# A change to a kernel

A Trainium2 kernel in raw Bass. Each change is traced through the code before it is run; then its result is given, and at the end why.

## The inputs

From the reference program:

~~~python
kernel_name = 'mk_prb_d1_jaxref_r8_f0dc4b'
~~~

The reference program's inputs, by name, type and shape:

~~~text
L0_attn_x: float32 [16, 256, 128]
L0_attn_in_proj_w: float32 [384, 128]
L0_attn_in_proj_b: float32 [384]
L0_attn_out_w: float32 [128, 128]
L0_attn_out_b: float32 [128]
L0_ffn_router_w: float32 [4, 128, 4]
L0_ffn_router_b: float32 [4, 4]
L0_ffn_ln_g: float32 [4, 4, 128]
L0_ffn_ln_b: float32 [4, 4, 128]
L0_ffn_w1: float32 [4, 4, 128, 512]
L0_ffn_b1: float32 [4, 4, 512]
L0_ffn_w2: float32 [4, 4, 512, 128]
L0_ffn_b2: float32 [4, 4, 128]
~~~

## The kernel

This version passes the check below. Parts that the changes do not touch are left out, as marked.

~~~python
import concourse.bass as bass
from concourse import mybir
from contextlib import ExitStack
def attention_and_experts_kernel(
    nc: bass.Bass,
    x_dram: bass.AP,
    in_proj_w: bass.AP,
    in_proj_b: bass.AP,
    out_w: bass.AP,
    out_b: bass.AP,
    router_w: bass.AP,
    router_b: bass.AP,
# ... lines 13 to 19 left out
):
# ... lines 21 to 26 left out
    B, S, D = x_dram.shape
    P = 128
    TB = S // P
    NT = B * TB
    L, E, _, F = w1_dram.shape
    FC = F // P
    GT = 4
    NG = NT // GT
    GN = GT * P
    EPS = 1e-5
# ... lines 37 to 39 left out
    SEL = TOP + 1
    CH = 4
    HC = NH // CH
    QC = HC * TOP
    SCALE = float(HD) ** -0.5
    HIGH = 0xFFFFF000
    K_TOP = 2
    LX = 2
    NX = LX * NG
    x_v = x_dram.rearrange("b (t p) h -> p (b t) h", p=P)
    out_v = out_dram.rearrange("b (t p) h -> p (b t) h", p=P)
    ctx = ExitStack()
    with ctx:
        def sb(name, shape, dt=fp32):
            return ctx.enter_context(nc.sbuf_tensor(name, shape, dt))
        def sem(name):
            return ctx.enter_context(nc.semaphore(name))
        x_in = sb("x_in", [P, NT, D])
        xn_all = sb("xn_all", [P, NT, D])
        state = sb("state", [P, NT, D])
        raw = sb("raw", [P, L * E * 2 * F])
        raw_v = raw[:].rearrange("p (l w e f) -> p l w e f", w=2, e=E, f=F)
        w1_raw = raw_v[:, :, 0]
        w2_raw = raw_v[:, :, 1]
        w1_hi = sb("w1_hi", [P, E, F], fp32r)
        w1_lo = sb("w1_lo", [P, E, F], fp32r)
        w1_gs = [sb(f"w1_g{i}", [P, F]) for i in range(2)]
        w2 = sb("w2", [P, E, FC, D])
        NB1 = L * E * FC
        COL_G, COL_B, COL_B1, COL_QKV = 0, L * E, 2 * L * E, 2 * L * E + NB1
# ... lines 70 to 76 stand in the diff
        rw_hi = sb("rw_hi", [P, LE1], fp32r)
        rw_lo = sb("rw_lo", [P, LE1], fp32r)
        rb = sb("rb", [P, LE1])
        rw_sum = sb("rw_sum", [P, LE1])
        b2 = sb("b2", [E, L + 1, D])
        proj = sb("proj", [P, 4, D])
# ... lines 83 to 88 stand in the diff
        slot = sb("slot", [P, SEL])
# ... lines 90 to 96 stand in the diff
        xT_lo = [sb(f"xT_lo{i}", [P, GN], fp32r) for i in range(2)]
        hid = [sb(f"hid{i}", [P, FC, GN]) for i in range(2)]
        stats = sb("stats", [P, GT, 6])
        mv = sb("mv", [P, GT, 2])
        ve = sb("ve", [P, GT])
        sd = sb("sd", [P, GT])
# ... lines 103 to 109 left out
        place = sb("place", [P, GT, E])
        chosen = sb("chosen", [P, GT, E])
        two = sb("two", [P, GT])
# ... lines 113 to 123 stand in the diff
        lane2 = sb("lane2", [P, GT, 2])
        mean = sb("mean", [P, GT])
        dev = sb("dev", [P, GT, D])
        q0 = sb("q0", [P, GT, D])
        q_hi = sb("q_hi", [P, GT, D])
# ... lines 129 to 133 left out
        var = sb("var", [P, GT])
        sqs = [sb(f"sqs{i}", [P, GT]) for i in range(7)]
        norm2 = sb("norm2", [P, GT])
# ... lines 137 to 142 left out
        root0 = sb("root0", [P, GT])
# ... lines 144 to 159 left out
        onehotT = [carve(S) for _ in range(2)]
# ... lines 161 to 164 left out
        mx = carve(CH)
# ... lines 166 to 171 left out
        ctxT = carve(SEL)
        res = carve(D)
        meanT = [carve(SEL) for _ in range(2)]
        bank = [ctx.enter_context(nc.psum_tensor(f"bank{i}", [P, GN], fp32)) for i in range(8)]
        h_ps = [bank[0], bank[1], bank[2], bank[0]]
        y_ps = bank[3:5]
        a_ps, t_ps, m_ps = bank[5], bank[6], bank[7]
        ld_x = [sem(f"ld_x{g}") for g in range(NG)]
        ld_rows = sem("ld_rows")
        ld_w1, ld_w2 = ([sem(f"ld_w{w}_{l}") for l in range(L)] for w in (1, 2))
        ld_proj, ld_small = sem("ld_proj"), sem("ld_small")
        pool_seq = sem("pool_seq")
        pool_const = sem("pool_const")
        pool_w2 = sem("pool_w2")
        pool_bias = sem("pool_bias")
        pool_alone = sem("pool_alone")
        pool_sd0 = sem("pool_sd0")
        pool_grp = sem("pool_grp")
        pool_sd = sem("pool_sd")
# ... lines 191 to 200 stand in the diff
        dve_xhat = sem("dve_xhat")
# ... lines 202 to 206 left out
        dve_y = sem("dve_y")
        dve_square = sem("dve_square")
        dve_xn = sem("dve_xn")
        pe_setup = sem("pe_setup")
        pe_b1 = sem("pe_b1")
# ... lines 212 to 215 left out
        pe_h = [sem(f"pe_h{f}") for f in range(FC)]
        pe_y = sem("pe_y")
        act_h = [sem(f"act_h{f}") for f in range(FC)]
        act_th = sem("act_th")
        act_seq = sem("act_seq")
        act_xn0 = sem("act_xn0")
# ... lines 222 to 225 left out
        act_kv = sem("act_kv")
        dve_onehot = sem("dve_onehot")
        pe_xq = sem("pe_xq")
# ... lines 229 to 239 left out
        dve_cx = sem("dve_cx")
# ... lines 241 to 244 left out
        dve_final = sem("dve_final")
        st_out = sem("st_out")
        class Own:
# ... lines 248 to 256 left out
            def wait(self, n=None):
                n = self.n if n is None else n
                if n > 0:
                    self.eng.wait_ge(self.s, n)
            def clear(self):
# ... lines 262 to 267 stand in the diff
            def load_x(g):
                sp.dma_start(x_in[:, g * GT:(g + 1) * GT, :],
                             x_v[:, g * GT:(g + 1) * GT, :]).then_inc(ld_x[g], 16)
            load_x(0)
            sp.dma_start(rows[COL_G:COL_B, :], ln_g.rearrange("l e h -> (l e) h")).then_inc(ld_rows, 16)
            sp.dma_start(rows[COL_B:COL_B1, :], ln_b.rearrange("l e h -> (l e) h")).then_inc(ld_rows, 16)
            sp.dma_start(rows[COL_B1:COL_QKV, :],
                         b1_dram.rearrange("l e (c p) -> (l e c) p", p=P)).then_inc(ld_rows, 16)
            sp.dma_start(rows[COL_QKV:NCOL, :],
# ... lines 277 to 292 stand in the diff
            act.dma_start(rw[:, 0:L * E], router_w.rearrange("l h e -> h l e")).then_inc(ld_small, 16)
            act.dma_start(rb[:, 0:L * E],
# ... lines 295 to 318 stand in the diff
            def keep_xbT(b2_):
                act.wait_ge(pe_row, b2_)
                nc.scalar.copy(xbT[:], t_ps[:, S:2 * S]).then_inc(act_xbT, 1)
            def keep_kv(b2_, s):
                act.wait_ge(pe_kv, b2_)
                nc.scalar.activation(kT[s][:], t_ps[:, 0:S], ACT.Identity,
                                     bias=cols[:, COL_QKV + 1:COL_QKV + 2])
                nc.scalar.copy(v[s][:].rearrange("p t h -> p (t h)"), t_ps[:, S:2 * S]).then_inc(act_kv, 1)
            def keep_res(b1):
                act.wait_ge(pe_res, b1)
                nc.scalar.copy(res[0:SEL, :], a_ps[0:SEL, 0:D]).then_inc(act_res, 1)
            def exponentials(b1):
                act.wait_ge(dve_mx, b1)
                for c in range(CH):
                    ins = nc.scalar.activation(
                        prob[0:QC, c, :], (a_ps, m_ps)[c // 2][0:QC, (c % 2) * S:(c % 2 + 1) * S], ACT.Exp,
                        bias=nmx[0:QC, c:c + 1], scale=SCALE, accum_out=den[0:QC, c:c + 1])
                ins.then_inc(act_exp, 1)
# ... lines 337 to 354 stand in the diff
                            act.wait_ge(pe_y, c[e])
                        act.wait_ge(pe_h[f], c[e])
                        nc.scalar.activation(
                            hid[e % 2][:, f, :], h_ps[f][:], ACT.Gelu,
                            bias=bias_l[:, e * FC + f:e * FC + f + 1],
                        ).then_inc(act_h[f], 1)
                    if attend and e == 0:
                        keep_xbT(b2_)
                        keep_res(b1)
                    if attend and e == 1:
# ... lines 365 to 383 stand in the diff
            own = Own(pool, pool_seq)
            def select(t, compare, fill, base, pattern, mult):
                return own(nc.gpsimd.affine_select(out=t, in_=t, compare_op=compare, fill=fill, base=base,
# ... lines 387 to 392 stand in the diff
            own(nc.gpsimd.memset(mean_col[:], 1.0 / S))
            own(nc.gpsimd.memset(top_row[:], 1.0))
            own(nc.gpsimd.memset(half[:], 0.5))
            own(nc.gpsimd.memset(rw[:, L * E:], 0.0))
            own(nc.gpsimd.memset(rb[:, L * E:], 0.0))
            own(nc.gpsimd.memset(b2[:, L, :], 0.0))
            own(nc.gpsimd.iota(slot[:], pattern=[[1, SEL]], base=0, channel_multiplier=0,
# ... lines 400 to 405 stand in the diff
            own(nc.gpsimd.memset(top_row[:, TOP:SEL], 0.0))
            own.wait()
# ... lines 408 to 419 stand in the diff
                nc.gpsimd.tensor_copy(xn_all[:, bass.ds(tile, GT), :], xn[:]).then_inc(pool_xn, 1)
            def take(tile, s):
# ... lines 422 to 434 stand in the diff
                nc.gpsimd.tensor_copy(state[:, bass.ds(tile, GT), :], grp[s][:]).then_inc(pool_store, 1)
            def bring(row, s):
                nc.gpsimd.tensor_copy(xb[s][:], xn_all[:, bass.ds(row * TB, TB), :])
# ... lines 438 to 505 stand in the diff
            own = Own(dve, dve_seq)
            def wide(t, n, m=D):
                return t.unsqueeze(2).to_broadcast([P, n, m])
            def exact_variance(tile):
                xg = x_in[:, bass.ds(tile, GT), :]
# ... lines 511 to 570 left out
            def exact_remainder():
                last = [None] * GT
# ... lines 573 to 580 left out
            def exact_quotient(g1):
# ... lines 582 to 586 left out
                dve.wait_ge(dve_xn, g1)
                k = own(V.tensor_tensor(rem[:], xn[:], xn[:], ALU.mult))
                own.wait(k)
                k = own(V.tensor_reduce(win[:], rem[:].rearrange("p t (w k) -> p t w k", w=4), X, ALU.add))
                own.wait(k)
                own(V.tensor_reduce(norm2[:], win[:], X, ALU.add), dve_square)
            def exact_norm(count, tile):
                dve.wait_ge(pool_root, count)
# ... lines 595 to 602 stand in the diff
                own(V.tensor_tensor(w1_lo[:, e], w1_g[:], w1_hi[:, e].bitcast(fp32), ALU.subtract), dve_w1)
            def group_stats(s, n2):
                dve.wait_ge(pool_grp, n2)
# ... lines 606 to 612 left out
            def normalise(s, n1, n2):
                dve.wait_ge(pool_sd, n2)
                own(V.reciprocal(rsd[:], sd[:]))
                own.wait()
                if n1 is not None:
                    dve.wait_ge(pe_xT, n1)
                for t in range(GT):
                    ins = V.tensor_scalar(xhat[:, t], grp[s][:, t], mv[:, t, 0:1], rsd[:, t:t + 1],
                                          ALU.subtract, ALU.mult)
                    own(ins, dve_xhat) if t == GT - 1 else own(ins)
            def split_xT(s, n2):
                dve.wait_ge(pe_xT, n2)
                own(V.tensor_copy(xT_hi[s][:], t_ps[:]))
                own.wait()
                own(V.tensor_tensor(xT_lo[s][:], t_ps[:], xT_hi[s][:].bitcast(fp32), ALU.subtract), dve_xT)
            def rank_experts(s, n2, col):
# ... lines 629 to 693 left out
            def keep_xq(b2_, s):
                dve.wait_ge(pe_xq, b2_)
                own(V.tensor_copy(xqT[:], t_ps[:, 0:SEL]))
                own(V.tensor_copy(meanT[s][:, TOP:SEL], t_ps[:, SEL:SEL + 1]))
                own(V.tensor_copy(onehotT[s][0:SEL, :], t_ps[0:SEL, P:P + S]), dve_xq)
            def spread_q(b2_, s):
                dve.wait_ge(pe_q, b2_)
                own(V.tensor_scalar(qT[:, 0:TOP], t_ps[:, 0:TOP], cols[:, COL_QKV:COL_QKV + 1], None, ALU.add))
                own.wait()
                own(V.tensor_tensor(qbd[s][:], qT[:, 0:TOP].unsqueeze(1).to_broadcast([P, NH, TOP]),
                                    heads[:], ALU.mult), dve_qbd)
# ... lines 705 to 721 left out
            def pick_heads(b1):
# ... lines 723 to 728 left out
                own(V.tensor_scalar(ctxT[:, 0:TOP], cx[:], cols[:, COL_QKV + 2:COL_QKV + 3], None,
                                    ALU.add), dve_cx)
            def add_attention(b1, tile):
                dve.wait_ge(pe_out, b1)
# ... lines 733 to 804 stand in the diff
                    maxima(b1)
                elif s == 0:
                    exact_root(n1)
# ... lines 808 to 863 stand in the diff
            pe.wait_ge(pool_const, 1)
            pe.wait_ge(ld_rows, 64)
            T.transpose(t_ps[:, 0:NCOL], rows[0:NCOL, :], ident[0:NCOL, 0:NCOL]).then_inc(pe_setup, 1)
            pe.wait_ge(ld_small, 64)
            T.matmul(y_ps[0][:, 0:LE1], ones[:], rw[:], start=True, stop=True).then_inc(pe_setup, 1)
            pe.wait_ge(dve_setup, 1)
            def transpose_x(n2, n1, b2_=None):
                pe.wait_ge(dve_xhat, n2)
                if n1 is not None:
                    pe.wait_ge(dve_xT, n1)
                if b2_ is not None:
                    pe.wait_ge(act_kv, b2_)
# ... lines 876 to 878 left out
            def route(s, n2, n1, col, b1=None):
# ... lines 880 to 891 left out
            def transpose_comb(s, n2):
                pe.wait_ge(dve_comb, n2)
                for t in range(GT):
                    ins = T.transpose(m_ps[0:E, t * P:(t + 1) * P], comb[s][:, t], ident[:])
                ins.then_inc(pe_combT, 1)
            def second_bias(n1, l):
                pe.wait_ge(pool_const, 1)
# ... lines 899 to 905 stand in the diff
                for f in range(FC):
                    if f == 0:
                        pe.wait_ge(act_h[FC - 1], c)
                    elif f == FC - 1:
                        pe.wait_ge(act_h[0], c1)
                    else:
                        pe.wait_ge(act_h[f], c)
# ... lines 913 to 915 left out
                    T.matmul(h_ps[f][:], lo, xT_hi[s][:], start=False, stop=True).then_inc(pe_h[f], 1)
            def outputs(e, c1, c2, w):
                pe.wait_ge(dve_y, c1)
                pe.wait_ge(pool_w2, w)
# ... lines 920 to 926 left out
            def row_first(b2_, s):
                pe.wait_ge(pool_row, b2_)
                for a in range(TB):
                    T.transpose(t_ps[:, a * P:(a + 1) * P], eb[s][:, a], ident[:])
                for a in range(TB):
                    ins = T.transpose(t_ps[:, S + a * P:S + (a + 1) * P], xb[s][:, a], ident[:])
                ins.then_inc(pe_row, 1)
            def row_kv(b2_):
                pe.wait_ge(act_xbT, b2_)
                pe.wait_ge(dve_onehot, b2_)
                T.matmul(t_ps[:, 0:S], projT[:, 1], xbT[:], start=True, stop=True)
                for a in range(TB):
                    ins = T.matmul(t_ps[:, S + a * D:S + (a + 1) * D], xbT[:, a * P:(a + 1) * P],
                                   projT[:, 2], start=True, stop=True)
                ins.then_inc(pe_kv, 1)
            def row_select(s):
                for a in range(TB):
                    T.transpose(t_ps[0:SEL, (1 + a) * P:(2 + a) * P], onehot[:, a], ident[:])
                for a in range(TB):
                    T.matmul(t_ps[:, 0:SEL], xb[s][:, a], onehot[:, a], start=(a == 0), stop=(a == TB - 1))
                for a in range(TB):
                    ins = T.matmul(t_ps[:, SEL:SEL + 1], xb[s][:, a], mean_col[:], start=(a == 0), stop=(a == TB - 1))
                ins.then_inc(pe_xq, 1)
            def row_q(b2_):
                pe.wait_ge(dve_xq, b2_)
                T.matmul(t_ps[:, 0:SEL], projT[:, 0], xqT[:], start=True, stop=True).then_inc(pe_q, 1)
# ... lines 953 to 959 left out
            def transpose_prob(b1):
                pe.wait_ge(dve_prob, b1)
                for a, ps in enumerate((a_ps, m_ps)):
                    for c in range(CH):
                        ins = T.transpose(ps[:, c * QC:(c + 1) * QC], prob[0:QC, c, a * P:(a + 1) * P],
                                          ident[0:QC, 0:QC])
                ins.then_inc(pe_pT, 1)
            def contexts(b1, s):
# ... lines 968 to 970 left out
                T.matmul(a_ps[:, 0:NH * TOP], v[s][:, 1], pT[:, 1], start=False, stop=True).then_inc(pe_cx, 1)
            def results(b1, s):
                T.matmul(a_ps[0:SEL, 0:D], meanT[s][:], ident[:], start=True, stop=False)
                T.matmul(a_ps[0:SEL, 0:D], top_row[:], ob[:], start=False, stop=False)
                T.matmul(a_ps[0:SEL, 0:D], ctxT[:], projT[:, 3], start=False, stop=True).then_inc(pe_res, 1)
            def spread_results(b1, s):
                pe.wait_ge(act_res, b1)
                for a in range(TB):
# ... lines 979 to 996 stand in the diff
                    pe.wait_ge(dve_qbd, b1)
                    row_first(b2_, 1 - s)
                    pe.wait_ge(dve_cx, b1)
# ... lines 1000 to 1005 left out
                if attend:
                    pe.wait_ge(dve_out, b1)
                    pe.wait_ge(dve_z, n1)
                    row_scores(s)
                    row_kv(b2_)
                hidden(s, 2, c[3], c[4], w[2])
                outputs(1, c[2], c[3], w[1])
# ... lines 1013 to 1055 stand in the diff
_INS = ["L0_attn_x", "L0_attn_in_proj_w", "L0_attn_in_proj_b", "L0_attn_out_w", "L0_attn_out_b",
        "L0_ffn_router_w", "L0_ffn_router_b", "L0_ffn_ln_g", "L0_ffn_ln_b", "L0_ffn_w1", "L0_ffn_b1",
# ... lines 1058 to 1074 left out
~~~

## The check

Each version is built for the chip and then run in the instruction-level simulator with its race detector on. The run must end, and the outputs must be finite and agree with the reference within bounds. A version can fail by a data race, a semaphore race, a deadlock, NaN or inf, wrong values, a read of memory that it has not written, or a refusal by the build. The simulator fills memory that was never written with NaN and refuses most reads of bytes that still belong to an earlier tile.

## Change 1, to the kernel above

~~~diff
--- before.py
+++ after.py
@@ -70,7 +70,9 @@
         NCOL = COL_QKV + 3
         rows = sb("rows", [P, P])
         cols = sb("cols", [P, NCOL])
-        bias1 = sb("bias1", [P, NB1])
+        ln_b_diag = sb("ln_b_diag", [P, L * E, L * E])
+        bias_rows = sb("bias_rows", [L * E, F])
+        bias1 = sb("bias1", [P, L * E, FC])
         bias_l = sb("bias_l", [P, E * FC])
         LE1 = (L + 1) * E
         rw = sb("rw", [P, LE1])
@@ -83,6 +85,7 @@
         projT = sb("projT", [P, 4, D])
         ob = sb("ob", [1, D])
         ident = sb("ident", [P, P])
+        eye = sb("eye", [P, L * E, L * E])
         ones = sb("ones", [P, P])
         before4 = sb("before4", [P, E, E])
         before = sb("before", [P, TB, S])
@@ -90,7 +93,7 @@
         heads = sb("heads", [P, NH, TOP])
         mean_col = sb("mean_col", [P, 1])
         top_row = sb("top_row", [1, SEL])
-        half = sb("half", [P, NT])
+        half = sb("half", [P, GT])
         grp = [sb(f"grp{i}", [P, GT, D]) for i in range(2)]
         xhat = sb("xhat", [P, GT, D])
         xT_hi = [sb(f"xT_hi{i}", [P, GN], fp32r) for i in range(2)]
@@ -113,11 +116,12 @@
         comb = [sb(f"comb{i}", [P, GT, E]) for i in range(2)]
         combT = sb("combT", [E, GN])
         stats0 = sb("stats0", [P, GT, 6])
-        mv0 = sb("mv0", [P, NT, 2])
-        ve0 = sb("ve0", [P, NT])
-        sd0 = sb("sd0", [P, NT])
-        rsd0 = sb("rsd0", [P, NT])
-        nmean0 = sb("nmean0", [P, NT])
+        mv0 = sb("mv0", [P, GT, 2])
+        ve0 = sb("ve0", [P, GT])
+        sd0 = sb("sd0", [P, GT])
+        rsd0 = sb("rsd0", [P, GT])
+        nmean0 = sb("nmean0", [P, GT])
+        x_dev = sb("x_dev", [P, GT, D])
         lane = sb("lane", [P, GT, 16])
         lane8 = sb("lane8", [P, GT, 2, 4])
         lane4 = sb("lane4", [P, GT, 4])
@@ -191,10 +195,13 @@
         pool_root = sem("pool_root")
         pool_xn = sem("pool_xn")
         pool_store = sem("pool_store")
+        pool_out = sem("pool_out")
         dve_seq = sem("dve_seq")
         dve_setup = sem("dve_setup")
         dve_var0 = sem("dve_var0")
         dve_rsd0 = sem("dve_rsd0")
+        dve_diag = sem("dve_diag")
+        dve_brow = sem("dve_brow")
         dve_b1 = sem("dve_b1")
         dve_w1 = sem("dve_w1")
         dve_var = sem("dve_var")
@@ -262,6 +269,11 @@
                 self.wait()
                 self.eng.sem_clear(self.s)
                 self.n = 0
+        def load_w2(eng, l):
+            eng.dma_start(w2_raw[:, l].rearrange("p e (c h) -> p e c h", h=D),
+                          w2_dram[l].rearrange("e (c p) h -> p e c h", p=P)).then_inc(ld_w2[l], 16)
+        def snap(eng, x):
+            return x if isinstance(x, int) else eng.snap(x)
         block = ctx.enter_context(nc.Block())
         @block.sync
         def _(sp):
@@ -277,16 +289,24 @@
                          in_proj_b.rearrange("(c p) -> c p", p=P)).then_inc(ld_rows, 16)
             def load_w1(l):
                 sp.dma_start(w1_raw[:, l], w1_dram[l].rearrange("e p f -> p e f")).then_inc(ld_w1[l], 16)
+            load_x(1)
             load_w1(0)
-            for g in range(1, NG):
+            for g in range(2, NG):
                 load_x(g)
+            sp.dma_start(proj[:, 0:3, :], in_proj_w.rearrange("(c p) h -> p c h", p=P)).then_inc(ld_proj, 16)
+            sp.dma_start(proj[:, 3, :], out_w).then_inc(ld_proj, 16)
             for l in range(1, L):
                 load_w1(l)
-            for g in range(NG):
-                sp.wait_ge(dve_final, g + 1)
-                sp.dma_start(out_v[:, g * GT:(g + 1) * GT, :],
-                             x_in[:, g * GT:(g + 1) * GT, :]).then_inc(st_out, 16)
-            sp.wait_ge(st_out, 16 * NG)
+            for l in range(1, L):
+                load_w2(sp, l)
+            with sp.Fori(0, NG - 1) as g:
+                sp.wait_ge(pool_out, sp.snap(g + 2))
+                sp.dma_start(out_v[:, bass.ds(g * GT, GT), :], x_in[:, bass.ds(g * GT, GT), :]).then_inc(st_out, 16)
+            for t in range(GT):
+                tile = (NG - 1) * GT + t
+                sp.wait_ge(dve_final, t + 1)
+                sp.dma_start(out_v[:, tile, :], x_in[:, tile, :]).then_inc(st_out, 16)
+            sp.wait_ge(st_out, 16 * (NG - 1 + GT))
         @block.scalar
         def _(act):
             own = Own(act, act_seq)
@@ -295,24 +315,19 @@
                           router_b.rearrange("l e -> (l e)").partition_broadcast(P)).then_inc(ld_small, 16)
             act.dma_start(b2[:, 0:L, :], b2_dram.rearrange("l e h -> e l h")).then_inc(ld_small, 16)
             act.dma_start(ob[:], out_b.unsqueeze(0)).then_inc(ld_small, 16)
-            def load_w2(l):
-                act.dma_start(w2_raw[:, l].rearrange("p e (c h) -> p e c h", h=D),
-                              w2_dram[l].rearrange("e (c p) h -> p e c h", p=P)).then_inc(ld_w2[l], 16)
-            load_w2(0)
-            act.dma_start(proj[:, 0:3, :], in_proj_w.rearrange("(c p) h -> p c h", p=P)).then_inc(ld_proj, 16)
-            act.dma_start(proj[:, 3, :], out_w).then_inc(ld_proj, 16)
-            for l in range(1, L):
-                load_w2(l)
+            load_w2(act, 0)
             for f in range(FC):
                 act.sem_inc(act_h[f], 1)
-            def first_norm(g):
-                tiles = range(g * GT, (g + 1) * GT)
-                for t in tiles:
-                    own(nc.scalar.activation(state[:, t], x_in[:, t], ACT.Identity, bias=nmean0[:, t:t + 1]))
-                own.wait()
-                for t in tiles:
-                    ins = nc.scalar.activation(state[:, t], state[:, t], ACT.Identity, scale=rsd0[:, t:t + 1])
-                    own(ins, act_xn0) if t == tiles[-1] else own(ins)
+            def first_norm(g1, tile):
+                act.wait_ge(dve_rsd0, g1)
+                xs = x_in[:, bass.ds(tile, GT), :]
+                for t in range(GT):
+                    own(nc.scalar.activation(x_dev[:, t], xs[:, t], ACT.Identity, bias=nmean0[:, t:t + 1]))
+                own.wait()
+                for t in range(GT):
+                    ins = nc.scalar.activation(state[:, bass.ds(tile, GT), :][:, t], x_dev[:, t], ACT.Identity,
+                                               scale=rsd0[:, t:t + 1])
+                    own(ins, act_xn0) if t == GT - 1 else own(ins)
             def weigh(n2):
                 act.wait_ge(dve_arg, n2)
                 nc.scalar.activation(th[:], arg[:], ACT.Tanh).then_inc(act_th, 1)
@@ -337,18 +352,13 @@
             def keep_pT(b1):
                 act.wait_ge(pe_pT, b1)
                 nc.scalar.copy(pT[:, 1, :], m_ps[:, 0:NH * TOP]).then_inc(act_pT, 1)
-            def layers(first, last, attend):
-                with act.Fori(first, last) as l:
-                    act.wait_ge(pool_bias, nc.scalar.snap(l + 1))
-                    with act.Fori(0, NG // 2) as i:
-                        for s in range(2):
-                            step(l, i, s, attend)
-            def step(l, i, s, attend):
+            def step(l, i, s, last):
                 n = l * NG + i * 2 + s
-                c = [nc.scalar.snap(n * E + k) for k in range(1, E + 1)]
-                n2 = nc.scalar.snap(n + 2)
-                if attend:
-                    b1, b2_ = nc.scalar.snap(n - (NX - 1)), nc.scalar.snap(n - (NX - 2))
+                attend = l >= LX
+                c = [snap(act, n * E + k) for k in range(1, E + 1)]
+                n2 = snap(act, n + 2)
+                if attend:
+                    b1, b2_ = snap(act, n - (NX - 1)), snap(act, n - (NX - 2))
                 for e in range(E):
                     for f in range(FC):
                         if f == 0:
@@ -365,19 +375,27 @@
                         keep_kv(b2_, 1 - s)
                     if attend and e == 2:
                         exponentials(b1)
+                    if l == 0 and not last and e == 1:
+                        first_norm(snap(act, n + 3), snap(act, n * GT + 2 * GT))
                 if attend:
                     keep_pT(b1)
                 weigh(n2)
-            act.wait_ge(dve_rsd0, 1)
-            first_norm(0)
+            first_norm(1, 0)
             weigh(1)
-            act.wait_ge(dve_rsd0, 2)
-            for g in range(1, NG):
-                first_norm(g)
-            layers(0, LX, False)
-            keep_xbT(1)
-            keep_kv(1, 0)
-            layers(LX, L, True)
+            first_norm(2, GT)
+            for l in range(L):
+                act.wait_ge(pool_bias, l + 1)
+                own.clear()
+                with act.Fori(0, NG // 2 - 1) as i:
+                    for s in range(2):
+                        step(l, i, s, last=False)
+                        if l == 0:
+                            own.clear()
+                for s in range(2):
+                    step(l, NG // 2 - 1, s, last=True)
+                    if l == LX - 1 and s == 1:
+                        keep_xbT(1)
+                        keep_kv(1, 0)
             keep_res(B + 1)
         @block.gpsimd
         def _(pool):
@@ -387,6 +405,7 @@
                                                    pattern=pattern, channel_multiplier=mult))
             own(nc.gpsimd.memset(ident[:], 0.0))
             own(nc.gpsimd.memset(ones[:], 1.0))
+            own(nc.gpsimd.memset(eye[:], 1.0))
             own(nc.gpsimd.memset(before4[:], 0.0))
             own(nc.gpsimd.memset(before[:], 0.0))
             own(nc.gpsimd.memset(heads[:], 1.0))
@@ -400,6 +419,7 @@
                                allow_small_or_imprecise_dtypes=True))
             own.wait()
             select(ident[:], ALU.not_equal, 1.0, 0, [[-1, P]], 1)
+            select(eye[:], ALU.is_equal, 0.0, 0, [[1, L * E], [-1, L * E]], 0)
             select(before4[:], ALU.is_ge, 1.0, 0, [[-1, E], [1, E]], 0)
             select(before[:], ALU.is_ge, 1.0, 0, [[-P, TB], [1, S]], -1)
             select(heads[:], ALU.is_ge, 0.0, 0, [[-HD, NH], [0, TOP]], 1)
@@ -408,12 +428,12 @@
             select(heads[:], ALU.is_ge, 0.0, HD - 1, [[HD, NH], [0, TOP]], -1)
             own.wait()
             pool.sem_inc(pool_const, 1)
-            def first_sd(g0, g1):
-                cols_ = slice(g0 * GT, g1 * GT)
-                nc.gpsimd.tensor_tensor(sd0[:, cols_], ve0[:, cols_], half[:, cols_], ALU.pow).then_inc(pool_sd0, 1)
+            def first_sd(g1):
+                pool.wait_ge(dve_var0, g1)
+                nc.gpsimd.tensor_tensor(sd0[:], ve0[:], half[:], ALU.pow).then_inc(pool_sd0, 1)
             def exact_root(square, count):
                 pool.wait_ge(dve_square, count)
-                nc.gpsimd.tensor_tensor(root0[:], square[:], half[:, 0:GT], ALU.pow).then_inc(pool_root, 1)
+                nc.gpsimd.tensor_tensor(root0[:], square[:], half[:], ALU.pow).then_inc(pool_root, 1)
             def keep_xn(g1, tile):
                 pool.wait_ge(dve_setup, 1)
                 pool.wait_ge(dve_xn, g1)
@@ -422,13 +442,22 @@
                 nc.gpsimd.tensor_copy(grp[s][:], state[:, bass.ds(tile, GT), :]).then_inc(pool_grp, 1)
             def deviation(n2):
                 pool.wait_ge(dve_var, n2)
-                nc.gpsimd.tensor_tensor(sd[:], ve[:], half[:, 0:GT], ALU.pow).then_inc(pool_sd, 1)
+                nc.gpsimd.tensor_tensor(sd[:], ve[:], half[:], ALU.pow).then_inc(pool_sd, 1)
             def place_w2(l, e):
-                nc.gpsimd.tensor_copy(w2[:, e].rearrange("p c h -> p (c h)"),
-                                      w2_raw[:, bass.ds(l, 1), e].rearrange("p o f -> p (o f)")
-                                      ).then_inc(pool_w2, 1)
+                if l > 0:
+                    pool.wait_ge(pe_y, (l * NG - 1) * E + e + 3)
+                pool.wait_ge(ld_w2[l], 16)
+                nc.gpsimd.tensor_copy(w2[:, e].rearrange("p c h -> p (c h)"), w2_raw[:, l, e]).then_inc(pool_w2, 1)
             def place_bias(l):
-                nc.gpsimd.tensor_copy(bias_l[:], bias1[:, bass.ds(l * (E * FC), E * FC)]).then_inc(pool_bias, 1)
+                pool.wait_ge(act_h[FC - 1], l * NG * E + 1)
+                pool.wait_ge(dve_b1, 1 if l == 0 else 2)
+                nc.gpsimd.tensor_copy(bias_l[:], bias1[:, l * E:(l + 1) * E].rearrange("p e c -> p (e c)")
+                                      ).then_inc(pool_bias, 1)
+            def output(c6, tile, s):
+                pool.wait_ge(dve_y, c6)
+                pool.sem_inc(pool_alone, 1)
+                xs = x_in[:, bass.ds(tile, GT), :]
+                nc.gpsimd.tensor_tensor(xs, xs, grp[s][:], ALU.add).then_inc(pool_out, 1)
             def store(c6, tile, s):
                 pool.wait_ge(dve_y, c6)
                 pool.sem_inc(pool_alone, 1)
@@ -438,68 +467,64 @@
                 nc.gpsimd.tensor_copy(ecol[s][:], norm[:, bass.ds(row * TB, TB)])
                 nc.gpsimd.tensor_copy(
                     eb[s][:], norm[:, bass.ds(row * TB, TB)].unsqueeze(2).to_broadcast([P, TB, P])).then_inc(pool_row, 1)
-            def step(l, i, s, attend):
+            def step(l, i, s, last):
                 n = l * NG + i * 2 + s
-                n1 = nc.gpsimd.snap(n + 1)
-                n2 = nc.gpsimd.snap(n + 2)
-                c6 = nc.gpsimd.snap(n * E + (E + 2))
+                n1, n2 = snap(pool, n + 1), snap(pool, n + 2)
+                c6 = snap(pool, n * E + (E + 2))
+                end = last and s == 1
                 pool.wait_ge(dve_setup, 1)
-                pool.wait_ge(pool_store, n1)
-                take(nc.gpsimd.snap(((i * 2 + (s + 1)) % NG) * GT), 1 - s)
+                pool.wait_ge(pool_store, snap(pool, n + 1) if l < L - 1 else NG * (L - 1) + 1)
+                if l == L - 1:
+                    pool.wait_ge(dve_setup, 1)
+                    pool.wait_ge(pool_out, snap(pool, i * 2 + (s + 1)))
+                if l == 0 and not last:
+                    pool.wait_ge(act_xn0, n2)
+                take(snap(pool, ((i * 2 + (s + 1)) % NG) * GT), 1 - s)
                 deviation(n2)
-                if attend:
-                    row = nc.gpsimd.snap((n - (NX - 2)) % B)
+                if l == 0 and not last:
+                    first_sd(snap(pool, n + 3))
+                if l >= LX:
                     pool.wait_ge(dve_setup, 1)
-                    pool.wait_ge(pe_xq, nc.gpsimd.snap(n - (NX - 1)))
-                    bring(row, s)
+                    pool.wait_ge(pe_xq, snap(pool, n - (NX - 1)))
+                    bring(snap(pool, (n - (NX - 2)) % B), s)
+                elif s == 0:
+                    exact_root(var, n1)
                 else:
-                    g1 = nc.gpsimd.snap(l * (NG // 2) + (i + 1))
-                    if s == 0:
-                        exact_root(var, nc.gpsimd.snap(l * NG + (i * 2 + 1)))
-                    else:
-                        keep_xn(g1, nc.gpsimd.snap(l * (NG // 2 * GT) + i * GT))
-                        exact_root(norm2, n1)
-                store(c6, nc.gpsimd.snap((i * 2 + s) * GT), s)
-            def place_layer(l):
-                pool.wait_ge(dve_setup, 1)
-                pool.wait_ge(act_h[FC - 1], nc.gpsimd.snap(l * (NG * E) + 1))
-                pool.wait_ge(dve_b1, 2)
-                place_bias(l)
-                for e in range(E):
-                    pool.wait_ge(dve_setup, 1)
-                    pool.wait_ge(pe_y, nc.gpsimd.snap(l * (NG * E) + (e - E + 3)))
-                    place_w2(l, e)
-            def layers(first, last, attend):
-                with pool.Fori(first, last) as l:
-                    if first > 0:
-                        place_layer(l)
-                    with pool.Fori(0, NG // 2) as i:
-                        for s in range(2):
-                            step(l, i, s, attend)
-            pool.wait_ge(dve_var0, 1)
-            first_sd(0, 1)
+                    keep_xn(snap(pool, l * (NG // 2) + (i + 1)), snap(pool, l * (NG // 2 * GT) + i * GT))
+                    exact_root(norm2, n1)
+                if end and l < L - 1:
+                    for e in range(E - 1):
+                        place_w2(l + 1, e)
+                if l < L - 1:
+                    store(c6, snap(pool, (i * 2 + s) * GT), s)
+                elif not end:
+                    output(c6, snap(pool, (i * 2 + s) * GT), s)
+                if end and l < L - 1:
+                    place_bias(l + 1)
+                    place_w2(l + 1, E - 1)
+            first_sd(1)
             pool.wait_ge(act_xn0, 1)
             take(0, 0)
             deviation(1)
-            pool.wait_ge(dve_var0, 2)
-            first_sd(1, NG)
-            pool.wait_ge(ld_w2[0], 16)
+            first_sd(2)
             for e in range(E):
                 place_w2(0, e)
-            pool.wait_ge(dve_b1, 1)
             place_bias(0)
             pool.sem_inc(pool_store, 1)
-            pool.wait_ge(act_xn0, NG)
-            layers(0, 1, False)
-            for l in range(1, L):
-                pool.wait_ge(ld_w2[l], 16)
-            layers(1, LX, False)
-            pool.wait_ge(pool_w2, LX * E)
-            pool.wait_ge(pool_xn, NG)
-            pool.wait_ge(dve_cx, 1)
-            for s in range(2):
-                bring(s, s)
-            layers(LX, L, True)
+            for l in range(L):
+                if l == L - 1:
+                    pool.sem_inc(pool_out, 1)
+                if l == LX:
+                    pool.wait_ge(pool_w2, LX * E)
+                    pool.wait_ge(pool_xn, NG)
+                    pool.wait_ge(dve_cx, 1)
+                    for s in range(2):
+                        bring(s, s)
+                with pool.Fori(0, NG // 2 - 1) as i:
+                    for s in range(2):
+                        step(l, i, s, last=False)
+                for s in range(2):
+                    step(l, NG // 2 - 1, s, last=True)
         @block.vector
         def _(dve):
             V = nc.vector
@@ -595,8 +620,8 @@
                 exact_sqrt(norm[:, bass.ds(tile, GT)], norm2[:], root0[:], [t[:] for t in sqs])
             def place_w1(l, e):
                 w1_g = w1_gs[e % 2]
-                own(V.tensor_scalar(w1_g[:], w1_raw[:, bass.ds(l, 1), e].rearrange("p o f -> p (o f)"),
-                                    cols[:, bass.ds(l * E + (COL_G + e), 1)], None, ALU.mult))
+                own(V.tensor_scalar(w1_g[:], w1_raw[:, l, e], cols[:, COL_G + l * E + e:COL_G + l * E + e + 1],
+                                    None, ALU.mult))
                 own.wait()
                 own(V.tensor_copy(w1_hi[:, e], w1_g[:]))
                 own.wait()
@@ -733,72 +758,78 @@
                 own(V.tensor_tensor(x_in[:, bass.ds(tile, TB), :],
                                     a_ps[:, 0:TB * D].rearrange("p (t h) -> p t h", h=D),
                                     x_in[:, bass.ds(tile, TB), :], ALU.add), dve_out)
-            def first_stats(g):
-                dve.wait_ge(ld_x[g], 16)
-                own.wait()
-                for t in range(GT):
-                    own(V.bn_stats(stats0[:, t], x_in[:, g * GT + t]))
-                own.wait()
-                for t in range(GT):
-                    own(V.bn_aggr(mv0[:, g * GT + t], stats0[:, t]))
-            def first_variance(g0, g1):
-                own.wait()
-                own(V.tensor_scalar(ve0[:, g0 * GT:g1 * GT], mv0[:, g0 * GT:g1 * GT, 1], EPS, None, ALU.add),
-                    dve_var0)
-            def first_deviation(g0, g1):
-                own(V.tensor_scalar(nmean0[:, g0 * GT:g1 * GT], mv0[:, g0 * GT:g1 * GT, 0], -1.0, None, ALU.mult))
-                own.wait()
-                own(V.reciprocal(rsd0[:, g0 * GT:g1 * GT], sd0[:, g0 * GT:g1 * GT]), dve_rsd0)
-            first_stats(0)
-            first_variance(0, 1)
+            def first_variance(g1, tile):
+                xs = x_in[:, bass.ds(tile, GT), :]
+                for t in range(GT):
+                    own(V.bn_stats(stats0[:, t], xs[:, t]))
+                own.wait()
+                for t in range(GT):
+                    own(V.bn_aggr(mv0[:, t], stats0[:, t]))
+                own.wait()
+                own(V.tensor_scalar(ve0[:], mv0[:, :, 1], EPS, None, ALU.add), dve_var0)
+            def first_deviation(g1):
+                own(V.tensor_scalar(nmean0[:], mv0[:, :, 0], -1.0, None, ALU.mult))
+                own.wait()
+                dve.wait_ge(pool_sd0, g1)
+                own(V.reciprocal(rsd0[:], sd0[:]), dve_rsd0)
+            def first_biases(m0, m1, count):
+                dve.wait_ge(pe_b1, count)
+                own(V.tensor_copy(bias_rows[0:m1, :], a_ps[0:m1, :]), dve_brow)
+                dve.wait_ge(pe_b1, count + 1)
+                own(V.tensor_tensor(bias1[:, m0:m1], a_ps[:, 0:FC * m1].rearrange("p (c m) -> p m c", m=m1)[:, m0:m1],
+                                    cols[:, COL_B1 + m0 * FC:COL_B1 + m1 * FC].rearrange("p (m c) -> p m c", c=FC),
+                                    ALU.add), dve_b1)
+            dve.wait_ge(ld_x[0], 16)
+            first_variance(1, 0)
             dve.wait_ge(pe_setup, 1)
             own(V.tensor_copy(cols[:], t_ps[:, 0:NCOL]))
-            dve.wait_ge(pool_sd0, 1)
-            first_deviation(0, 1)
+            first_deviation(1)
             dve.wait_ge(pe_setup, 2)
             own(V.tensor_copy(rw_sum[:], y_ps[0][:, 0:LE1]))
             own(V.tensor_copy(rw_hi[:], rw[:]))
             own.wait()
+            own(V.tensor_tensor(ln_b_diag[:], cols[:, COL_B:COL_B1].unsqueeze(2).to_broadcast([P, L * E, L * E]),
+                                eye[:], ALU.mult), dve_diag)
             own(V.tensor_tensor(rw_lo[:], rw[:], rw_hi[:].bitcast(fp32), ALU.subtract), dve_setup)
+            dve.wait_ge(ld_x[1], 16)
+            first_variance(2, GT)
             group_stats(0, 1)
+            first_deviation(2)
+            normalise(0, None, 1)
             dve.wait_ge(ld_w1[0], 16)
             place_w1(0, 0)
-            normalise(0, None, 1)
-            for g in range(1, NG):
-                first_stats(g)
-                if g == 2:
-                    split_xT(0, 1)
-            first_variance(1, NG)
+            split_xT(0, 1)
+            place_w1(0, 1)
             rank_experts(0, 1, 0)
-            place_w1(0, 1)
+            first_biases(0, E, 1)
             combine(0, 1)
-            dve.wait_ge(pool_sd0, 2)
-            first_deviation(1, NG)
-            dve.wait_ge(pe_b1, 1)
-            own(V.tensor_tensor(bias1[:, 0:E * FC], a_ps[:, 0:E * FC], cols[:, COL_B1:COL_B1 + E * FC], ALU.add),
-                dve_b1)
             for e in range(2, E):
                 place_w1(0, e)
-            dve.wait_ge(pe_setup, 3)
-            own(V.tensor_copy(projT[:].rearrange("p c h -> p (c h)"), a_ps[:]))
-            own.wait()
+            for g in range(2, NG):
+                dve.wait_ge(ld_x[g], 16)
             dve.sem_inc(dve_y, 2)
-            def step(l, i, s, attend):
+            def step(l, i, s, last):
                 n = l * NG + i * 2 + s
-                c = {k: V.snap(n * E + k) for k in range(3, E + 3)}
-                n1, n2 = V.snap(n + 1), V.snap(n + 2)
-                g_tile = l * (NG // 2 * GT) + i * GT
-                if attend:
-                    b1, b2_ = V.snap(n - (NX - 1)), V.snap(n - (NX - 2))
+                c = {k: snap(V, n * E + k) for k in range(3, E + 3)}
+                n1, n2 = snap(V, n + 1), snap(V, n + 2)
+                g_tile = snap(V, l * (NG // 2 * GT) + i * GT)
+                attend = l >= LX
+                place = last and s == 1 and l < L - 1
+                if l == 0 and not last:
+                    first_variance(None, snap(V, n * GT + 2 * GT))
+                if attend:
+                    b1, b2_ = snap(V, n - (NX - 1)), snap(V, n - (NX - 2))
                 keep_combT(n1)
                 if attend:
                     rank_tokens(b2_, 1 - s)
                 add_z(s, n1)
                 if attend:
-                    add_attention(b1, V.snap(((n - (NX - B + 1)) % B) * TB))
+                    add_attention(b1, snap(V, ((n - (NX - B + 1)) % B) * TB))
                 group_stats(1 - s, n2)
                 if not attend and s == 0:
-                    exact_variance(V.snap(g_tile))
+                    exact_variance(g_tile)
+                if l == 0 and not last:
+                    first_deviation(snap(V, n + 3))
                 add_y(s, 0, c[3])
                 normalise(1 - s, n1, n2)
                 if attend:
@@ -808,56 +839,60 @@
                 else:
                     exact_remainder()
                 add_y(s, 1, c[4])
+                if place:
+                    place_w1(l + 1, 0)
                 split_xT(1 - s, n2)
                 if attend:
                     probabilities(b1)
                 elif s == 1:
-                    exact_quotient(V.snap(l * (NG // 2) + (i + 1)))
-                if attend:
+                    exact_quotient(snap(V, l * (NG // 2) + (i + 1)))
+                if attend:
+                    keep_xq(b2_, 1 - s)
                     keep_pT(b1)
-                    keep_xq(b2_, 1 - s)
                 add_y(s, 2, c[5])
-                rank_experts(1 - s, n2, V.snap(((n + 1) // NG) * E))
+                if place:
+                    place_w1(l + 1, 1)
+                rank_experts(1 - s, n2, snap(V, ((n + 1) // NG) * E))
                 if attend:
                     spread_q(b2_, 1 - s)
                     pick_heads(b1)
                 combine(1 - s, n2)
                 if not attend and s == 1:
-                    exact_norm(n1, V.snap(g_tile))
+                    exact_norm(n1, g_tile)
                 add_y(s, 3, c[6])
+                if place:
+                    for e in range(2, E):
+                        place_w1(l + 1, e)
                 own.clear()
-            def layers(first, last, attend):
-                own.clear()
-                with dve.Fori(first, last) as l:
-                    if first > 0:
-                        for e in range(E):
-                            place_w1(l, e)
-                        own.clear()
-                    with dve.Fori(0, NG // 2) as i:
-                        for s in range(2):
-                            step(l, i, s, attend)
-            layers(0, 1, False)
-            dve.wait_ge(pe_b1, 2)
-            own(V.tensor_tensor(bias1[:, E * FC:], a_ps[:, 0:NB1 - E * FC], cols[:, COL_B1 + E * FC:COL_QKV],
-                                ALU.add), dve_b1)
-            for l in range(1, L):
-                dve.wait_ge(ld_w1[l], 16)
-            layers(1, LX, False)
-            dve.wait_ge(pool_w2, LX * E)
-            for t in (onehotT[1], meanT[0], meanT[1], mx):
-                own(V.memset(t[:], 0.0))
-            own(V.memset(ctxT[:], 0.0), dve_cx)
-            dve.wait_ge(dve_cx, 1)
-            rank_tokens(1, 0)
-            keep_xq(1, 0)
-            spread_q(1, 0)
-            layers(LX, L, True)
+            own.clear()
+            for l in range(L):
+                if l == LX:
+                    dve.wait_ge(pool_w2, LX * E)
+                    for t in (onehotT[1], meanT[0], meanT[1], mx):
+                        own(V.memset(t[:], 0.0))
+                    own(V.memset(ctxT[:], 0.0), dve_cx)
+                    dve.wait_ge(dve_cx, 1)
+                    rank_tokens(1, 0)
+                    keep_xq(1, 0)
+                    spread_q(1, 0)
+                    own.clear()
+                with dve.Fori(0, NG // 2 - 1) as i:
+                    for s in range(2):
+                        step(l, i, s, last=False)
+                if l == 0:
+                    first_biases(E, L * E, 3)
+                if l == 1:
+                    dve.wait_ge(pe_setup, 3)
+                    own(V.tensor_copy(projT[:].rearrange("p c h -> p (c h)"), a_ps[:]))
+                for s in range(2):
+                    if l < L - 1:
+                        dve.wait_ge(ld_w1[l + 1], 16)
+                    step(l, NG // 2 - 1, s, last=True)
             add_attention(B + 1, (B - 1) * TB)
             dve.wait_ge(dve_out, B + 1)
-            dve.wait_ge(pool_store, NX * L // LX + 1)
-            for g in range(NG):
-                own(V.tensor_tensor(x_in[:, g * GT:(g + 1) * GT, :], x_in[:, g * GT:(g + 1) * GT, :],
-                                    state[:, g * GT:(g + 1) * GT, :], ALU.add), dve_final)
+            for t in range(GT):
+                tile = (NG - 1) * GT + t
+                own(V.tensor_tensor(x_in[:, tile, :], x_in[:, tile, :], grp[1][:, t], ALU.add), dve_final)
         @block.tensor
         def _(pe):
             T = nc.tensor
@@ -899,7 +934,7 @@
                 pe.wait_ge(dve_combT, n1)
                 for t in range(GT):
                     ins = T.matmul(m_ps[:, t * D:(t + 1) * D], combT[:, t * P:(t + 1) * P],
-                                   b2[:, bass.ds(l, 1), :].rearrange("e o h -> e (o h)"), start=True, stop=True)
+                                   b2[:, l, :], start=True, stop=True)
                 ins.then_inc(pe_z, 1)
             def hidden(s, e, c, c1, w):
                 pe.wait_ge(dve_w1, w)
@@ -979,18 +1014,24 @@
                     ins = T.matmul(a_ps[:, a * D:(a + 1) * D], onehotT[s][0:SEL, a * P:(a + 1) * P],
                                    res[0:SEL, :], start=True, stop=True)
                 ins.then_inc(pe_out, 1)
-            def first_biases(ms):
-                for j, m in enumerate(ms):
-                    for f in range(FC):
-                        ins = T.matmul(a_ps[:, j * FC + f:j * FC + f + 1], w1_raw[:, m // E, m % E, f * P:(f + 1) * P],
-                                       cols[:, COL_B + m:COL_B + m + 1], start=True, stop=True)
+            def first_biases(m0, m1, count):
+                for m in range(m0, m1):
+                    ins = T.matmul(a_ps[0:m1, :], ln_b_diag[:, m, 0:m1], w1_raw[:, m // E, m % E],
+                                   start=(m == m0), stop=(m == m1 - 1))
                 ins.then_inc(pe_b1, 1)
-            def step(l, i, s, w, attend):
+                pe.wait_ge(dve_brow, count)
+                for f in range(FC):
+                    ins = T.transpose(a_ps[:, f * m1:(f + 1) * m1], bias_rows[0:m1, f * P:(f + 1) * P],
+                                      ident[0:m1, 0:m1])
+                ins.then_inc(pe_b1, 1)
+            def step(l, i, s):
                 n = l * NG + i * 2 + s
-                c = {k: T.snap(n * E + k) for k in range(1, E + 2)}
-                n1, n2 = T.snap(n + 1), T.snap(n + 2)
-                if attend:
-                    b1, b2_ = T.snap(n - (NX - 1)), T.snap(n - (NX - 2))
+                attend = l >= LX
+                w = [l * E + (e + 1) for e in range(E)]
+                c = {k: snap(T, n * E + k) for k in range(1, E + 2)}
+                n1, n2 = snap(T, n + 1), snap(T, n + 2)
+                if attend:
+                    b1, b2_ = snap(T, n - (NX - 1)), snap(T, n - (NX - 2))
                 hidden(s, 0, c[1], c[2], w[0])
                 transpose_comb(s, n1)
                 if attend:
@@ -1013,43 +1054,44 @@
                 transpose_x(n2, n1, b2_ if attend else None)
                 hidden(s, 3, c[4], c[5], w[3])
                 if attend:
-                    transpose_prob(b1)
                     pe.wait_ge(dve_xT, n2)
                     row_select(1 - s)
+                    transpose_prob(b1)
                 outputs(2, c[3], c[4], w[2])
-                route(1 - s, n2, n1, T.snap(((n + 1) // NG) * E), b1 if attend else None)
+                route(1 - s, n2, n1, snap(T, ((n + 1) // NG) * E), b1 if attend else None)
                 if attend:
                     row_q(b2_)
                     contexts(b1, s)
                 outputs(3, c[4], c[5], w[3])
-            def layers(first, last, attend):
-                with pe.Fori(first, last) as l:
-                    w = [T.snap(l * E + (e + 1)) for e in range(E)]
-                    with pe.Fori(0, NG // 2) as i:
-                        for s in range(2):
-                            step(l, i, s, w, attend)
             transpose_x(1, None)
             pe.wait_ge(ld_w1[0], 16)
-            first_biases(range(E))
+            pe.wait_ge(dve_diag, 1)
             route(0, 1, None, 0)
-            pe.wait_ge(ld_proj, 32)
-            pe.wait_ge(dve_b1, 1)
-            for c in range(4):
-                ins = T.transpose(a_ps[:, c * D:(c + 1) * D], proj[:, c, :], ident[:])
-            ins.then_inc(pe_setup, 1)
+            first_biases(0, E, 1)
             pe.sem_inc(pe_y, 2)
-            pe.wait_ge(dve_w1, E)
-            layers(0, 1, False)
-            for l in range(1, L):
-                pe.wait_ge(ld_w1[l], 16)
-            first_biases(range(E, L * E))
-            layers(1, LX, False)
-            row_first(1, 0)
-            row_kv(1)
-            pe.wait_ge(act_kv, 1)
-            row_select(0)
-            row_q(1)
-            layers(LX, L, True)
+            for l in range(L):
+                if l == LX:
+                    row_first(1, 0)
+                    row_kv(1)
+                    pe.wait_ge(act_kv, 1)
+                    row_select(0)
+                    row_q(1)
+                with pe.Fori(0, NG // 2 - 1) as i:
+                    for s in range(2):
+                        step(l, i, s)
+                if l == 0:
+                    for m in range(1, L):
+                        pe.wait_ge(ld_w1[m], 16)
+                    pe.wait_ge(dve_b1, 1)
+                    first_biases(E, L * E, 2)
+                for s in range(2):
+                    step(l, NG // 2 - 1, s)
+                if l == 0:
+                    pe.wait_ge(ld_proj, 32)
+                    pe.wait_ge(dve_b1, 2)
+                    for c in range(4):
+                        ins = T.transpose(a_ps[:, c * D:(c + 1) * D], proj[:, c, :], ident[:])
+                    ins.then_inc(pe_setup, 1)
             pe.wait_ge(dve_cx, B + 1)
             results(B + 1, 1)
             spread_results(B + 1, 1)
~~~

### Trace

1. The diff, hunk by hunk.
 - Buffers: adds `ln_b_diag`, `bias_rows`, `eye`, `x_dev`. `bias1` becomes 3-D. `half`, `mv0`, `ve0`, `sd0`, `rsd0`, `nmean0` shrink from NT to GT.
 - Semaphores: adds `pool_out`, `dve_diag`, `dve_brow`.
 - SP: loads are reordered, the W2 loads of layers 1 and up move here, and the output loop is dynamic plus four final tiles.
 - ACT: `first_norm` runs one group per step in layer 0, through `x_dev`.
 - Pool: `first_sd` is per group, W2 and bias placement move into the last step of a layer, and `output` replaces `store` in the last layer.
 - DVE: statistics are per group, `place_w1` is in the last step, `first_biases` is in two parts, and `keep_xq` comes before `keep_pT`.
 - PE: bias through diagonal matmuls and transposes in `a_ps`, and `row_select` comes before `transpose_prob`.
 - All: the layer loop becomes Python, with the last two steps peeled.

2. Sizes. `hidden(s, 3, ...)` gives E=4. `bias_rows[0:m1, :]` takes `a_ps[0:m1, :]`, so F=512 and FC=4. The attended steps fit B with L=4, NG=B/2, NX=B, TB=2. New bytes per partition: `ln_b_diag` 1024, `eye` 1024, `bias_rows` 2048, and `x_dev` 2048 if D=128, less the shrinkage. The total cannot be formed, since many allocations are left out.

3. Bias values. `select(eye[:], ALU.is_equal, 0.0, 0, [[1, L*E], [-1, L*E]], 0)` keeps 1 where m=j. So `ln_b_diag[:, m, j]` is ln_b of m on the diagonal, and matmul m adds only to row m. Part two has m=4..15 into 16 rows, and rows 0..3 get 0. Transpose f puts row m at column f*m1+m, and `"p (c m) -> p m c"` reads exactly that. `cols` is read as (m c), matching the load order (l e c). Only one input is in PSUM. The values close.

4. Bias counts. PE: matmul `pe_b1`=1, waits `dve_brow`>=1, transposes give 2. Part two gives 3, waits `dve_brow`>=2, then 4. DVE waits 1, 2, then 3, 4. `a_ps` is rewritten only after `dve_b1`>=1, and by the projection transposes after `dve_b1`>=2. The second copy into `bias_rows` follows `pe_b1`>=3, so the first transposes are finished. `eye` reaches DVE through `pool_const` and `pe_setup`>=2. `cols` is covered by `own.wait()` before `ln_b_diag`. Does `route`, now before `first_biases`, leave scores in `a_ps`? Its destination is in omitted lines. The later `transpose_comb` into `m_ps`, guarded by `dve_comb` alone, suits scores in `m_ps`, but this is not shown.

5. First norms, prologue. DVE `first_deviation(2)` rewrites `nmean0`. Can ACT still read it for group 0? `group_stats(0, 1)` precedes it and waits `pool_grp`>=1. Pool gives that after `act_xn0`>=1, so no. `first_sd(2)` rewrites `sd0` after `deviation(1)` waited for `dve_var`>=1, which follows the first reciprocal. No cycle: `group_stats` needs only `take(0, 0)`, and Pool reaches `first_sd(2)` after it.

6. In the loop, n=0: DVE computes the variance of group 2 (`dve_var0`=3). Pool waits `act_xn0`>=2, takes group 1, does `deviation(2)`, then `first_sd(3)`. DVE `first_deviation(3)` waits `pool_sd0`>=3. ACT waits `dve_rsd0`>=3 after gelu e=1. DVE gets there through z, which needs no gelu of e=2 as far as the printed order shows. A middle n is the same with n+3. The last looped trip n=NG-3 normalises group NG-1 (`act_xn0`=NG).

7. Peeled step n=NG-2 takes group NG-1 with no `act_xn0` wait. Is it ordered? Pool waits `pool_store`>=NG-1, so the store of step NG-3 is done, which waited `dve_y` for expert 3. That needs `pe_y`, hence the gelus of e=3 of that step, later on ACT than `first_norm`. The Trainium skill states ScalarE's queue is strict FIFO, and those gelus come behind the norm. Closed by `act_h` through `pool_store`. At n=NG-1 the take wraps to group 0, whose store is long complete.

8. ACT own counter: cleared at layer start and after every looped step in layer 0, so each traced trip begins at 0. The peeled steps do not use it. DVE clears at the end of every step, and the biases between loop and peel add nothing to its own counter.

9. Weight replacement, last step n=l*NG+NG-1. `place_w1(l+1, 0)` follows `add_y(s, 1, c[4])`: `pe_y`>=nE+4 is output 1, behind hidden 0, 1 and 2 on PE, whose matmuls complete in order. Expert 1 follows output 2, and 2 and 3 follow output 3. `dve_w1` runs l*E+e+1 as `w` asks. Pool waits `(l*NG-1)*E+e+3` with the new l, which is nE+e+3, exactly output e. `place_bias` waits `act_h[FC-1]`>=l*NG*E+1, the initial 1 plus all gelus of the old layer, and `dve_b1`>=2. ACT waits `pool_bias`>=l+1 before using it. Pool's waits before `store` need outputs 0..2 only, which no later Pool work holds up: `exact_root(norm2, n1)` comes ahead of them.

10. Carved storage. DVE still waits `pool_w2`>=LX*E, and Pool's `bring` waits `dve_cx`>=1. PE's last read of `w1_raw` is in layer 0, before `pe_b1`=4. `projT` is written in layer 1 after `pe_setup`>=3, and `row_kv` reads it after `dve_onehot`>=1, later on DVE.

11. Swapped attention order. PE: `dve_xT`, `row_select`, `transpose_prob`. DVE: `split_xT`, `probabilities`, `keep_xq`, `keep_pT`. Each wait's producer comes earlier. `keep_xq` writes `meanT[1-s]` and `onehotT[1-s]`, and the previous row's use of that slot appears to lie between `pe.wait_ge(dve_cx, b1)` and `row_select`. Those lines are omitted, but the closing `results(B + 1, 1)` fits that slot pattern.

12. Last layer. `pool_store` reaches 1+NG*(L-1), the awaited constant. `pool_out` starts at 1, step k waits k+1, and output k makes k+2. So `grp[1-s]` is free before the take, and SP's `g + 2` is output g.

13. Does `output` meet x_in before its attention? Step k adds attention to row NG+k-1, and output k touches rows 2k and 2k+1. At k=NG-2 row 2k+1=2NG-3 is the row added in that very step, before `dve_y` c6. Smaller k are earlier still. For group NG-1, DVE adds rows 2NG-2 and 2NG-1 first, waits `dve_out`>=B+1, then adds `grp[1]`. The last take writes `grp[0]`, not `grp[1]`. Later attention rows are disjoint from tiles being stored. `st_out` totals 16*(NG-1+4) as waited.

14. `pool_alone` now gets one increment fewer at the very end. No printed line waits on it.

15. Weighing: no step reached a fault. The riskiest new access is the unguarded take at n=NG-2, closed by `pool.wait_ge(pool_store, ...)` through `dve_y` and `act_h`. Next is `output` on `x_in`, closed by `pool.wait_ge(dve_y, c6)`. The open points are the unseen space total and the bank of `route`. The forecast is a pass.

Verdict before the run: it passes the check (chance of passing: 80 in 100).

### Result

The version passed the check.

## Why change 1 passed

A near version deadlocked:

~~~text
DeadlockException: Deadlock detected!
simulate(): machine quiescent with 29 timeline(s) still parked — deadlock:
  core 0 I-1159: parked on SemWait { wait: SyncWait { sync_type: semaphore, id: 132, ant_name: Some("dve_setup"), wait_mode: sem_ge_imm, wait_value: Some(1), wait_reg: None }, receive_overhead_ns: 8 }
  core 0 I-117: parked on SemWait { wait: SyncWait { sync_type: semaphore, id: 134, ant_name: Some("dve_rsd0"), wait_mode: sem_ge_imm, wait_value: Some(1), wait_reg: None }, receive_overhead_ns: 8 }
[cut]
~~~

From that version to this one (the hunks that bear on the fault; 4 others are left out):

~~~diff
--- before.py
+++ after.py
@@ -431,5 +430,4 @@
             pool.sem_inc(pool_const, 1)
             def first_sd(g1):
-                pool.wait_ge(dve_setup, 1)
                 pool.wait_ge(dve_var0, g1)
                 nc.gpsimd.tensor_tensor(sd0[:], ve0[:], half[:], ALU.pow).then_inc(pool_sd0, 1)
@@ -826,9 +826,9 @@
                 if attend:
                     add_attention(b1, snap(V, ((n - (NX - B + 1)) % B) * TB))
-                if l == 0 and not last:
-                    first_deviation(snap(V, n + 3))
                 group_stats(1 - s, n2)
                 if not attend and s == 0:
                     exact_variance(g_tile)
+                if l == 0 and not last:
+                    first_deviation(snap(V, n + 3))
                 add_y(s, 0, c[3])
                 normalise(1 - s, n1, n2)
@@ -1067,6 +1067,6 @@
             pe.wait_ge(ld_w1[0], 16)
             pe.wait_ge(dve_diag, 1)
+            route(0, 1, None, 0)
             first_biases(0, E, 1)
-            route(0, 1, None, 0)
             pe.sem_inc(pe_y, 2)
             for l in range(L):
~~~

The easiest place to break is the start-up handshake over `sd0`. In this version `first_sd(1)` waits only for `dve_var0`, which `first_variance(1, 0)` has raised, so Pool can raise `pool_sd0` for `first_deviation(1)`. Only later does DVE raise `dve_setup`, with `rw_lo`.

The near version put `pool.wait_ge(dve_setup, 1)` first in `first_sd`. Pool then waited for `dve_setup`, while DVE waited in `first_deviation(1)` for `pool_sd0`, before the instruction that raises `dve_setup`. The message fits: I-1159 is parked on `dve_setup` (likely Pool), and I-117 on `dve_rsd0` >= 1 (likely ACT in `first_norm(1, 0)`). The rule comes from the code: a wait must not need an increment that lies behind its own consumer.

A second cycle in the near version, not run, stood in the DVE step. `first_deviation(n + 3)` came before `group_stats`, yet Pool issues the matching `first_sd` after `deviation(n2)`, which needs `dve_var` from `group_stats`. The present order removes it. On PE, `route` now also precedes `first_biases`, which waits for `dve_brow`. DVE raises that after `rank_experts`, which likely needs the route; its body is left out.

On a chip. No chip run of this version is shown, and a pass in the simulator leaves that open.

The trace in hindsight. Step 6 comes closest to the deciding point: it follows `deviation(2)`, then `first_sd(3)`, then `first_deviation(3)`, with DVE reaching the last without a later gelu. Step 5 clears the second group's start-up but does not spell out that `first_sd(1)` must not need `dve_setup`, the point where the near version stopped. The PE order of `route` and `dve_brow` was not tested as a cycle. The pass settles for the simulator the open doubts on total space (step 2), the destination of `route` (step 4) and slot reuse behind omitted lines (step 11). Step 4's placing of scores in `m_ps` stays a guess.

To carry over. When a prologue is split into per-group handshakes between two engines, list each wait against the other engine's program order, and check that no wait needs an increment issued after the instruction it must release.
